# A change to a kernel

A Trainium2 kernel in Tile. Each change is traced through the code before it is run; then its result is given, and at the end why.

## The kernel

This version passes the check below. Parts that the changes do not touch are left out, as marked.

~~~python
from contextlib import ExitStack
from types import SimpleNamespace
import concourse.bass as bass
import concourse.tile as tile
from concourse import mybir
from concourse.masks import make_identity
from concourse._compat import with_exitstack
F32 = mybir.dt.float32
F32R = mybir.dt.float32r
I32 = mybir.dt.int32
AF = mybir.ActivationFunctionType
ALU = mybir.AluOpType
AX = mybir.AxisListType
PSUM = bass.MemoryType.PSUM
P = 128
D = 256
H = 16
HD = 16
HT = 8
G = 4
TG = G * P
# ... lines 22 to 25 left out
FP4_LEAST = 1.25 * FP4_MAGIC
FP4_TIE = 1.0 + 2.0**-22
# ... lines 28 to 54 left out
):
    nc = tc.nc
    NB, S, _ = x.shape
    NG = NB * S // TG
    GB = S // TG
    CB = S // P
    NI = w_gate.shape[0]
    NM = memories.shape[0]
# ... lines 63 to 67 left out
    WP = 88
# ... lines 69 to 72 left out
    xn_pool = ctx.enter_context(tc.tile_pool(name="xn_pool", bufs=1))
    ln_pool = ctx.enter_context(tc.tile_pool(name="ln_pool", bufs=2))
# ... lines 75 to 78 left out
    raw = raw_stack.enter_context(tc.tile_pool(name="raw", bufs=1, side="right"))
# ... lines 80 to 87 left out
    X = []
# ... lines 89 to 111 left out
    mem_d = w_l1.tile([P, 2, NM, HD], F32, name="mem_d")
# ... lines 113 to 134 left out
    nc.gpsimd.affine_select(
        out=blk8, in_=ones[:, 0:HT], pattern=[[-HD, HT]], compare_op=ALU.is_ge, fill=0.0, base=0,
        channel_multiplier=1,
    )
    nc.gpsimd.affine_select(
        out=blk8, in_=blk8, pattern=[[HD, HT]], compare_op=ALU.is_ge, fill=0.0, base=HD - 1,
# ... lines 141 to 143 left out
    nc.vector.tensor_reduce(
        pm, blk8.rearrange("p (h e) -> p e h", e=2), AX.X, ALU.add
    )
    def order_keeper():
        last = {}
        def pin(ins):
            e = ins.ins.engine
            if e in last:
                tc.add_manual_dep(
                    ins.ins, last[e].name,
                    mybir.DependencyInfo(
                        mybir.DependencyClass.NoSync, mybir.DependencyReason.DATA
                    ),
                    reason="order",
                )
# ... lines 159 to 172 stand in the diff
                    r.bitcast(I32), va.bitcast(I32), -0.5, float(RSQRT_SEED), ALU.mult, ALU.add
# ... lines 174 to 180 stand in the diff
            pin(nc.vector.scalar_tensor_tensor(r, h, 1.5, r, ALU.add, ALU.mult))
        return seed, newton, newton, newton, newton
    def statistics(sizes, dues):
        mv = ln_pool.tile([P, NG * G, 2], F32, tag="ln_mv", name="ln_mv")
        lr = ln_pool.tile([P, NG * G], F32, tag="ln_r", name="ln_r")
        lb = ln_pool.tile([P, NG * G], F32, tag="ln_b", name="ln_b")
# ... lines 187 to 203 stand in the diff
            n, span = len(shares), due - begun
# ... lines 205 to 216 stand in the diff
                nc.scalar.activation(
                    dst[:, j, :], X[g][:, j, :], AF.Identity, bias=lb[:, n : n + 1]
# ... lines 219 to 241 stand in the diff
        lo = pool.tile([P, D], F32, tag="b_lo", name="b_lo")
        nc.vector.tensor_tensor(lo, b, hi.bitcast(F32), ALU.subtract)
        top = pool.tile([P, D], F32, tag="b_top", name="b_top")
        nc.vector.tensor_scalar(top, hi.bitcast(F32), ident[:, 0:1], None, ALU.mult)
        nc.vector.scalar_tensor_tensor(rows, lo, ident[:, 1:2], top, ALU.mult, ALU.add)
    def fp4_scale(v, pool, mul):
        vb = v.rearrange("p (b k) -> p b k", k=16)
        np_, nb, _ = vb.shape
        am = pool.tile([P, nb], F32, tag="q_am", name="q_am")[:np_]
        nc.vector.tensor_reduce(am, vb, AX.X, ALU.max, apply_absolute_value=True)
        sc = pool.tile([P, nb], F32, tag="q_sc", name="q_sc")[:np_]
        nc.vector.tensor_scalar(sc, am, -1.0 / 6.0, -1e-12, ALU.mult, ALU.min)
        rs = pool.tile([P, nb], F32, tag="q_rs", name="q_rs")[:np_]
        nc.vector.tensor_scalar(rs, sc, -FP4_TIE, None, ALU.mult)
        nc.vector.reciprocal(rs, rs)
        mul.tensor_tensor(vb, vb, rs[:, :, None].to_broadcast([np_, nb, 16]), ALU.mult)
        return sc
    def fp4_round(v, sc, pool, mul):
        vb = v.rearrange("p (b k) -> p b k", k=16)
        np_, nb, _ = vb.shape
        mg = pool.tile([P, nb * 16], F32, tag="q_mg", name="q_mg")[:np_]
        nc.scalar.activation(mg, v, AF.Abs, scale=FP4_MAGIC)
        nc.vector.scalar_tensor_tensor(v, mg, FP4_LEAST, v, ALU.max, ALU.add)
        nc.vector.scalar_tensor_tensor(v, mg, FP4_LEAST, v, ALU.max, ALU.subtract)
        mul.tensor_tensor(vb, vb, sc[:, :, None].to_broadcast([np_, nb, 16]), ALU.mult)
    def transpose_group(src, dst, psum, tag, both_act=False, pin=lambda ins: ins):
        for k in range(2):
            pt = psum.tile([P, TG], F32, tag=tag, name="pt")
            for j in range(G):
                pin(
                    nc.tensor.transpose(
                        pt[:, j * P : (j + 1) * P], src[:, j, k * P : (k + 1) * P], ident
                    )
                )
            if k == 0 or both_act:
                nc.scalar.copy(dst[:, k, :], pt)
            else:
                pin(nc.vector.tensor_copy(dst[:, k, :], pt))
    def fp4_first(xn, mg, pool):
        v = xn.rearrange("p t d -> p (t d)")
        vb = v.rearrange("p (b k) -> p b k", k=16)
# ... lines 283 to 299 stand in the diff
    with (
        tc.tile_pool(name="prep_ps", bufs=2, space=PSUM, side="right") as prep_ps,
        tc.tile_pool(name="prep_q", bufs=2, side="right") as prep_q,
    ):
        for q in range(2):
            parts = []
            for src, dst in ((wg_n, wg), (wu_n, wu)):
                half = src[:, 4 * q : 4 * q + 4, :].rearrange("p c k -> p (c k)")
                parts.append((src, dst, half, fp4_scale(half, prep_q, nc.gpsimd)))
            for src, dst, half, sc in parts:
                fp4_round(half, sc, prep_q, nc.gpsimd)
                for k in range(2):
                    pt = prep_ps.tile([P, 4, WP], F32, tag="pt", name="pt")
                    for c in range(4):
                        nc.tensor.transpose(
                            pt[:, c, :], src[:, 4 * q + c, k * P : (k + 1) * P], ident[:WP, :WP]
                        )
# ... lines 317 to 326 stand in the diff
        for i, (k0, kn) in enumerate(DCH):
            pt = ps.tile([P, D], F32, tag=tag, name="ptd")
            for c in range(2):
                nc.tensor.transpose(
                    pt[:kn, c * P : (c + 1) * P], wd_n[:, c, k0 : k0 + kn], ident
                )
            nc.scalar.copy(wd[:kn, i, :], pt[:kn, :])
# ... lines 334 to 355 left out
    def prep_decay(prep):
# ... lines 357 to 364 left out
        nc.vector.scalar_tensor_tensor(A0.lng, A0.lng, 0.0, ea, ALU.min, ALU.subtract)
# ... lines 366 to 389 left out
    def prep_ternary(w, raw_w, prep, ps, tag):
# ... lines 391 to 393 left out
        nc.vector.tensor_reduce(
            ab, raw_w.rearrange("p k n -> p (k n)"), AX.X, ALU.add, apply_absolute_value=True
# ... lines 396 to 400 left out
        nc.vector.reciprocal(rc, rc)
        for q in range(2):
# ... lines 403 to 407 left out
            nc.vector.scalar_tensor_tensor(
                w[:, part, :].rearrange("p k n -> p (k n)"), wf, 0.5, lo,
                ALU.is_gt, ALU.subtract,
            )
    memb = w_l1.tile([P, 2, NM, 2, HD], F32, name="memb")
# ... lines 413 to 416 left out
    def prep_memory(prep):
# ... lines 418 to 432 left out
                    nrm_d[:, c, m : m + 1], 1.0, ALU.mult, ALU.mult,
                )
        nc.scalar.activation(gsig, gsig, AF.Sigmoid)
        nc.vector.tensor_scalar(gneg, gsig, -1.0, 1.0, ALU.mult, ALU.add)
        nc.vector.tensor_copy(
# ... lines 438 to 444 stand in the diff
            ps_t = st.enter_context(tc.tile_pool(name="f0_pt", bufs=2, space=PSUM))
            ps_h = st.enter_context(tc.tile_pool(name="f0_ph", bufs=2, space=PSUM))
            ps_o = st.enter_context(tc.tile_pool(name="f0_po", bufs=1, space=PSUM))
# ... lines 448 to 456 stand in the diff
                xts[g] = xn
            def norm_scale(g):
                xn = xts[g]
                xts[g] = (xn, scale(xn.rearrange("p t d -> p (t d)"), lnp, NI + 88))
            def norm_turn(g):
                xn = xts[g][0] if g else xts[g]
                xt = lnp.tile([P, 2, TG], F32, tag="xt", name="xt")
                transpose_group(xn, xt, ps_t, "pt", both_act=True)
                xts[g] = xt
            def scale(v, pool, at):
                vb = v.rearrange("p (b k) -> p b k", k=16)
                _, nb, _ = vb.shape
                am, sp = qp[:, at : at + nb], qp[:, at + nb : at + 2 * nb]
                pin(nc.vector.tensor_reduce(am, vb, AX.X, ALU.max, apply_absolute_value=True))
                pin(nc.vector.tensor_scalar(sp, am, -1.0 / 6.0, -1e-12, ALU.mult, ALU.min))
                rs = pool.tile([P, nb], F32, tag="q_rs", name="q_rs")
                pin(nc.vector.tensor_scalar(rs, sp, -FP4_TIE, None, ALU.mult))
                pin(nc.vector.reciprocal(rs, rs))
                sc = pool.tile([P, nb], F32, tag="q_sc", name="q_sc")
                nc.scalar.copy(sc, sp)
                pin(
                    nc.gpsimd.tensor_tensor(
                        vb, vb, rs[:, :, None].to_broadcast([P, nb, 16]), ALU.mult
                    )
                )
                return sc
            def round_(parts):
                for v, sc, mg in parts:
                    nc.scalar.activation(mg, v, AF.Abs, scale=FP4_MAGIC)
                    for op in (ALU.add, ALU.subtract):
                        pin(
                            nc.vector.scalar_tensor_tensor(v, mg, FP4_LEAST, v, ALU.max, op)
                        )
                    vb = v.rearrange("p (b k) -> p b k", k=16)
                    pin(
                        nc.gpsimd.tensor_tensor(
                            vb, vb, sc[:, :, None].to_broadcast(list(vb.shape)), ALU.mult
                        )
                    )
            def x_part(g):
                xn, sc = xts[g]
                mg = lnp.tile([P, G * D], F32, tag="q_mg", name="q_mg", bufs=1)
                return xn.rearrange("p t d -> p (t d)"), sc, mg
            def hidden(i):
                g, j = divmod(i, G)
                xt = xts[g]
                h = hp.tile([P, NI], F32, tag="h", name="h")
                for q in range(2):
                    cols = slice(q * NHALF, (q + 1) * NHALF)
                    pg = ps_h.tile([P, NHALF], F32, tag="pg", name="pg", bufs=1)
                    pu = ps_h.tile([P, NHALF], F32, tag="pu", name="pu")
                    for w, ps in ((wg, pg), (wu, pu)):
                        for k in range(2):
                            nc.tensor.matmul(
                                ps,
                                lhsT=xt[:, k, j * P : (j + 1) * P],
                                rhs=w[:, k, cols],
                                start=(k == 0),
                                stop=(k == 1),
                            )
                    sg = hp.tile([P, NHALF], F32, tag="sg", name="sg")
                    nc.scalar.activation(sg, pg, AF.Silu)
                    pin(nc.vector.tensor_tensor(h[:, cols], sg, pu, ALU.mult))
                hs[i] = h
            def rounding(i):
                parts = []
                if i % G == 2 and i // G + 1 < NG:
                    parts.append(x_part(i // G + 1))
                if i:
                    parts.append((*hs[i - 1], qp[:, 0:NI]))
                round_(parts)
            def turn(i):
                h, _ = hs.pop(i)
                ht = hp.tile([P, len(DCH), P], F32, tag="ht", name="ht")
                pa = ps_t.tile([P, 4, P], F32, tag="pt", name="pt")
# ... lines 532 to 534 left out
                pb = ps_t.tile([P, 2, P], F32, tag="pt", name="pt")
# ... lines 536 to 540 left out
            def down(i):
                g, j = divmod(i, G)
                ht = hts.pop(i)
                po = ps_o.tile([P, D], F32, tag="po", name="po")
                for c, (_, kn) in enumerate(DCH):
                    nc.tensor.matmul(
                        po,
# ... lines 548 to 552 left out
                pin(
                    nc.vector.scalar_tensor_tensor(
                        X[g][:, j, :], po, 0.5, X[g][:, j, :], ALU.mult, ALU.add
                    )
                )
            def first(i):
# ... lines 559 to 561 left out
                if i < NG * G:
                    hidden(i)
                rounding(i)
                if i < NG * G:
                    hs[i] = (hs[i], scale(hs[i], hp, NI))
                if g + 1 < NG:
                    if j == 0:
                        norm(g + 1)
                    elif j == 1:
                        norm_scale(g + 1)
# ... lines 572 to 579 stand in the diff
                        raw_stack.close()
                        load_a0()
                    elif i == 5:
                        with tc.tile_pool(name="prep_a0", bufs=1) as prep:
                            prep_decay(prep)
                    elif i in (6, 9):
                        w_t, rows = ((w1, w1_t), (w2, w2_t))[i // 9]
                        pool = raw_w_stack.enter_context(tc.tile_pool(name="raw_w", bufs=1))
                        raw_w[0] = pool.tile(list(w_t.shape), F32, name="raw_w")
# ... lines 589 to 591 left out
                    elif i in (8, 11):
                        with tc.tile_pool(name="prep_f1", bufs=1) as prep:
                            prep_ternary((w1, w2)[i // 11], raw_w[0], prep, ps_o, "po")
                        raw_w_stack.close()
                    elif i == 12:
                        with tc.tile_pool(name="prep_m", bufs=1) as prep:
                            prep_memory(prep)
            n = NG * G
            for i in range(n + 3):
                if i <= n:
                    first(i)
                if 0 <= i - 2 < n:
# ... lines 604 to 610 stand in the diff
            tp = st.enter_context(tc.tile_pool(name="f1_t", bufs=4))
            ps_t = st.enter_context(tc.tile_pool(name="f1_pt", bufs=2, space=PSUM))
# ... lines 613 to 626 stand in the diff
                xn = xns.pop(g)
                xh = lnp.tile([P, 2, TG], F32R, tag="xh", name="xh")
                xl = lnp.tile([P, 2, TG], F32R, tag="xl", name="xl")
                for k in range(2):
                    pt = ps_t.tile([P, TG], F32, tag="pt", name="pt")
                    for j in range(G):
                        nc.tensor.transpose(
# ... lines 634 to 644 stand in the diff
                for f in range(NF):
                    ph = ps_h.tile([P, TG], F32, tag="ph", name="ph")
                    for k in range(2):
                        for xt in (xh, xl):
                            nc.tensor.matmul(
                                ph,
                                lhsT=w1[:, k, f * P : (f + 1) * P],
                                rhs=xt[:, k, :],
                                start=(k == 0 and xt is xh),
                                stop=(k == 1 and xt is xl),
                            )
# ... lines 656 to 664 stand in the diff
                for j in range(G):
                    po = ps_o.tile([P, D], F32, tag="po", name="po")
                    nc.tensor.matmul(po, lhsT=ones_r, rhs=b2_r, start=True, stop=False)
                    for f in range(NF):
                        for ht in (hh, hl):
                            nc.tensor.matmul(
                                po,
                                lhsT=ht[:, f, j * P : (j + 1) * P],
                                rhs=w2[:, f, :],
# ... lines 674 to 696 stand in the diff
        rows = slice(32 * r, 32 * r + 32)
        for m in range(2):
            pin(
                nc.tensor.matmul(
                    sc[:, m, :], lhsT=kt[rows, m, :], rhs=qz[rows, m], start=True, stop=True
                )
            )
    def weigh_score(pin, sc, weight, ap):
        at = ap.tile([P, 4, P], F32, tag="at", name="at")
        pin(
            nc.vector.tensor_tensor(
                at, sc.rearrange("p m (e t) -> p (m e) t", e=2), weight, ALU.mult
# ... lines 709 to 711 left out
    def spaced_values(pool):
        out = []
        for n in range(4):
            vz = pool.tile([P, HT, 3, HD], F32, name=f"vz_{n}")
            nc.gpsimd.memset(vz[:, :, 1, :], 0.0)
            out.append(vz)
        return out
    def state_products(pin, kd, vz, pst):
        for m in range(2):
            for r in range(4):
                pin(
                    nc.tensor.matmul(
                        pst[32 * r : 32 * r + 32, m],
# ... lines 725 to 730 left out
    def state_update(pin, pst, before, sp):
        after = sp.tile([P, 2, 2, HD], F32, tag="state", name="state")
        if before is None:
            pin(
                nc.vector.tensor_tensor(
                    after, pst, pm[:, None, :, None].to_broadcast([P, 2, 2, HD]), ALU.mult
                )
            )
        else:
            for e in range(2):
                pin(
                    nc.vector.scalar_tensor_tensor(
                        after[:, :, e, :], pst[:, :, e, :], pm[:, e : e + 1],
                        before[:, :, e, :], ALU.mult, ALU.add,
                    )
                )
        return after
    def recalled(pin, qs, before, py):
        for m in range(2):
            for r in range(4):
                rows = slice(32 * r, 32 * r + 32)
                pin(
                    nc.tensor.matmul(
                        py[rows, m, :],
                        lhsT=before[rows, m].rearrange("p e i -> p (e i)"),
# ... lines 756 to 761 left out
    def weighed(pin, vz, ats, py, begin):
        for m in range(2):
            for e in range(2):
                for r in range(4):
                    pair = vz[:, 4 * m + r].rearrange("p a i -> p (a i)")
                    pin(
                        nc.tensor.matmul(
                            py[32 * r : 32 * r + 32, m, :],
                            lhsT=pair[:, HD * e : HD * e + 2 * HD],
                            rhs=ats[r][:, 2 * m + e, :],
                            start=begin and m == 0 and e == 0,
# ... lines 773 to 775 left out
                    )
    def whole(pin, dst, parts):
        for n, (lhsT, rhs) in enumerate(parts):
            pin(
                nc.tensor.matmul(
# ... lines 781 to 787 stand in the diff
            ap = st.enter_context(tc.tile_pool(name="a0_at", bufs=8))
            sp = st.enter_context(tc.tile_pool(name="a0_s", bufs=3))
            vp = st.enter_context(tc.tile_pool(name="a0_v", bufs=1))
            ps_b = st.enter_context(tc.tile_pool(name="a0_pb", bufs=2, space=PSUM))
# ... lines 792 to 800 stand in the diff
                ln.normalize(xn, g)
                xns[g] = xn
            def norm_turn(g):
                xt = lnp.tile([P, 2, TG], F32, tag="xt", name="xt")
                transpose_group(xns.pop(g), xt, ps_b, "pb", both_act=True, pin=pin)
# ... lines 806 to 808 left out
                proj[g] = (xt, qz, qg, kt)
            def project(g, m, of_q, ps=ps_b, tag="pb"):
                xt, qz, qg, kt = proj[g]
                pp = ps.tile([P, TG], F32, tag=tag, name="pq" if of_q else "pk")
                lo = m * P if of_q else D + m * P
                whole(pin, pp, [(A0.wqkv[:, k, lo : lo + P], xt[:, k, :]) for k in range(2)])
# ... lines 815 to 824 left out
                def decayed():
                    pin(
                        nc.vector.scalar_tensor_tensor(
# ... lines 828 to 830 left out
                            A0.gq[:, m, None, :].to_broadcast([P, G, P]),
                            ALU.add,
# ... lines 833 to 835 left out
                later.append(decayed)
            def settle():
                for do in later:
                    do()
                later.clear()
            def keys(i):
                g, j = divmod(i, G)
                xt, _, _, kt = proj[g]
# ... lines 844 to 876 left out
            for i in range(n + 3):
# ... lines 878 to 886 left out
                if 0 <= a < n:
                    vz, kd = chunk[a]
                    _, qz, qg, kt = proj[a // G]
                    cols = slice(a % G * P, (a % G + 1) * P)
                    scs = []
                    for r in range(4):
                        sc = ps_s.tile([P, 2, 2 * P], F32, tag="sc", name="sc")
                        score_products(pin, kt[:, :, cols], qz[:, :, :, cols], sc, r)
                        scs.append(sc)
                if 0 <= b < n:
                    vz_b, ats, before, qg_b = chunk.pop(b)
                    py = ps_m.tile([P, 2, P], F32, tag="pm", name="py")
                    if before is not None:
                        cols = slice(b % G * P, (b % G + 1) * P)
                        recalled(pin, lambda m: qg_b[:, m, cols], before, py)
                    weighed(pin, vz_b, ats, py, before is None)
                    yt = cp.tile([P, 2, P], F32, tag="yt", name="yt")
                    nc.scalar.copy(yt, py)
                    ys[b] = yt
                if 0 <= a < n:
                    ats = [weigh_score(pin, scs[r], A0.dec[:, r], ap) for r in range(4)]
                    before = state.pop(a, None)
                    if kd is not None:
                        pst = ps_m.tile([P, 2, 2, HD], F32, tag="pm", name="pst")
                        state_products(pin, kd, vz, pst)
                        kept = None
                        if before is not None:
                            kept = sp.tile([P, 2, 2, HD], F32, tag="kept", name="kept")
                            pin(
                                nc.vector.tensor_tensor(
                                    kept, before,
                                    A0.gs[:, :, None, None].to_broadcast([P, 2, 2, HD]),
# ... lines 919 to 921 left out
                        state[i] = state_update(pin, pst, kept, sp)
                    chunk[a] = (vz, ats, before, qg)
                ahead = i < n and g + 1 < NG
                if ahead and j == 0:
                    norm_turn(g + 1)
                if i < n:
                    keys(i)
                    if ahead:
                        project(g + 1, j // 2, j % 2 == 0)
# ... lines 931 to 943 stand in the diff
                    whole(
                        pin, po,
                        [(ones_r, A0.ob2)] + [(yt[:, m, :], A0.ow[:, m, :]) for m in range(2)],
                    )
                    def added(po=po, xc=X[c // G][:, c % G, :]):
# ... lines 949 to 955 stand in the diff
            cp = st.enter_context(tc.tile_pool(name="a1_c", bufs=2))
            ap = st.enter_context(tc.tile_pool(name="a1_at", bufs=5))
            sp = st.enter_context(tc.tile_pool(name="a1_s", bufs=3))
            vp = st.enter_context(tc.tile_pool(name="a1_v", bufs=1))
            ps_s = st.enter_context(tc.tile_pool(name="a1_ps", bufs=4, space=PSUM))
            ps_n = st.enter_context(tc.tile_pool(name="a1_pn", bufs=1, space=PSUM))
# ... lines 962 to 971 stand in the diff
                xn = xn_pool.tile([P, G, D], F32, tag="xn", name="xn")
                ln.normalize(xn, g)
                xns[g] = xn
            def norm_turn(g, banks, both_act=True):
                xt = bp.tile([P, 2, TG], F32, tag="xt", name="xt")
                xn = xns.pop(g)
                for k in range(2):
                    pt = bank(banks[k], [P, TG], "pt")
                    for j in range(G):
                        pin(
                            nc.tensor.transpose(
                                pt[:, j * P : (j + 1) * P], xn[:, j, k * P : (k + 1) * P], ident
                            )
                        )
                    if k == 0 or both_act:
                        nc.scalar.copy(xt[:, k, :], pt)
                    else:
                        pin(nc.vector.tensor_copy(xt[:, k, :], pt))
                sq = bp.tile([P, 2, TG], F32, tag="sq", name="sq")
                sk = bp.tile([P, 2, TG], F32, tag="sk", name="sk")
                proj[g] = (xt, sq, sk)
            def project(g, m, of_q, pp):
                xt, sq, sk = proj[g]
                w, dst = (wq, sq) if of_q else (wkv, sk)
                whole(
                    pin, pp, [(w[:, k, m * P : (m + 1) * P], xt[:, k, :]) for k in range(2)]
# ... lines 998 to 1001 left out
                def elu():
                    pin(
                        nc.vector.scalar_tensor_tensor(
                            dst[:, m, :], pp, 0.0, ee, ALU.max, ALU.add
# ... lines 1006 to 1011 left out
            def running_sum(g, m):
                sk = proj[g][2]
                kc = lnp.tile([P, TG], F32, tag=f"kc_{m}", name="kc", bufs=1)
                pin(
                    nc.vector.tensor_tensor_scan(
                        kc, ones[:, 0:1].to_broadcast([P, TG]), sk[:, m, :],
                        0.0 if g % GB == 0 else carry[m], ALU.mult, ALU.add,
# ... lines 1019 to 1024 left out
            def divisors(g, pr):
                xt, sq, sk = proj[g]
# ... lines 1027 to 1044 left out
            def weigh(b):
# ... lines 1046 to 1049 left out
                wide = [P, 8, NM, 2]
# ... lines 1051 to 1074 left out
                def shares():
# ... lines 1076 to 1097 left out
            def keys(i):
                g, j = divmod(i, G)
                xt, sq, sk = proj[g][:3]
# ... lines 1101 to 1155 left out
            for i in range(n + 5):
# ... lines 1157 to 1159 left out
                if i == 0:
                    waiting = []
                    for u in range(min(GB + 1, NG)):
                        norm_turn(u, (2, 3), False)
                        if u < GB and u + 1 < NG:
                            xns[u + 1] = xn_pool.tile([P, G, D], F32, tag="xn", name="xn")
                        for v in range(G if u < GB else 1):
                            pp = ps_s.tile([P, TG], F32, tag="sc", name="pq" if v % 2 else "pk")
                            waiting.append((project(u, v // 2, v % 2 == 1, pp), u, v))
                            if u < GB and u + 1 < NG:
                                ln.normalize(xns[u + 1], u + 1, v)
                            if len(waiting) > 1 or u == GB:
                                elu, *at_ = waiting.pop(0)
# ... lines 1173 to 1175 left out
                        if u:
                            if waiting and waiting[0][1] == u - 1:
                                waiting.pop(0)[0]()
# ... lines 1179 to 1197 left out
                        scs[r] = ps_s.tile([P, 2, 2 * P], F32, tag="sc", name="sc")
                        score_products(pin, sk[:, :, cols], qz, scs[r], r)
                def remembered(r):
                    if 0 <= b < n:
                        pmos[r] = bank(r, [P, 2, NM * 2 * HD], "pmo")
                        memory_products(b, r, pmos[r])
                def weigh_one(r):
                    if 0 <= a < n:
                        ats[r] = weigh_score(
                            pin, scs[r], tri[:, None, :].to_broadcast([P, 4, P]), ap
# ... lines 1208 to 1221 left out
                if 0 <= b < n:
# ... lines 1223 to 1228 left out
                    nt = cp.tile([P, 2, P], F32, tag="nt", name="nt")
                    nc.scalar.copy(nt, py)
                    chunk[b] = (nt, mo, rw_b)
                if 0 <= a < n:
                    psd = bank(1, [P, 64 + NR + 32], "psd")
                    pst = psd[:, 0:64].rearrange("p (m e i) -> p m e i", m=2, e=2)
                    if kd is not None:
                        state_products(pin, kd, vz, pst)
                divide = j == 3 and t < NG
                if divide:
                    divisors(t, bank(3, [P, TG], "pr"))
                if 0 <= a < n:
                    rt = proj[a // G][3]
                    pin(
                        nc.tensor.transpose(
                            psd[:, 64 : 64 + NR + 32], rt[:, a % G * P : (a % G + 1) * P],
                            ident[: NR + 32, : NR + 32],
                        )
# ... lines 1247 to 1261 stand in the diff
                    mixing[2]()
                weigh_one(3)
                if 0 <= d < n:
                    y = ys.pop(d).rearrange("p (m h) i -> p m (h i)", m=2)
                    pt = bank(0 if divide else 3, [P, 2, P], "pyt")
                    for m in range(2):
                        pin(nc.tensor.transpose(pt[:, m, :], y[:, m, :], ident))
                    yt = cp.tile([P, 2, P], F32, tag="yt", name="yt")
                    nc.scalar.copy(yt, pt)
                    ys[d] = yt
# ... lines 1272 to 1278 stand in the diff
                    elif i % CB == 1:
                        mixing[3]()
                last = t + 1 if j == 3 else t
                elu = None
                if i < n and last < NG:
                    m, of_q = (j + 1) % 4 // 2, j % 2 == 0
                    elu = project(last, m, of_q, bank(2, [P, TG], "pq" if of_q else "pk"))
                    if not of_q:
                        held["sum"] = (last, m)
                if 0 <= c < n:
                    nt, mo_c, rw_c = chunk.pop(c)
# ... lines 1290 to 1292 left out
                    y = cp.tile([P, H, HD], F32, tag="y", name="y")
                    pin(
                        nc.vector.tensor_tensor(
                            y, pn.rearrange("p m (h i) -> p (m h) i", i=HD),
                            rw_c[:, NR:NQ, None].to_broadcast([P, H, HD]), ALU.mult,
# ... lines 1298 to 1300 left out
                    for m in range(NM):
                        nc.gpsimd.tensor_tensor(
                            yv, yv, mo_c[:, :, :, m, :].rearrange("p r c n -> p c r n"), ALU.add
# ... lines 1304 to 1308 left out
                if 0 <= a < n:
                    chunk[a] = (vz, [ats[r] for r in range(4)], before, rw)
                if 0 <= e < n:
                    yt = ys.pop(e)
                    po = bank(1, [P, D], "po")
                    whole(pin, po, [(yt[:, m, :], wo[:, m, :]) for m in range(2)])
                if i < n and i % CB == 0:
                    mixing[1](bank(0, [P, NR], "pl"))
                if i < n and j == 2 and t + 1 < NG:
                    norm_turn(t + 1, (3, 0))
                if i < n:
                    keys(i)
                if elu:
                    elu()
                if 0 <= e < n:
                    xe = X[e // G][:, e % G, :]
# ... lines 1325 to 1345 stand in the diff
    from concourse.bass_utils import run_bass_kernel_spmd
    def turned(name):
        return np.ascontiguousarray(np.asarray(inputs[name]).T)
    x = np.ascontiguousarray(inputs["L0_attn_x"])
    gamma = np.ascontiguousarray(inputs["L0_attn_gamma_raw"])
    given = {
# ... lines 1352 to 1357 left out
        "gamma_rep": np.repeat(gamma, HD),
# ... lines 1359 to 1375 left out
    for name, a in given.items():
        a = np.ascontiguousarray(a)
        arrays[f"in_{name}"] = a
        args[name] = nc.dram_tensor(
            f"in_{name}", a.shape, mybir.dt.from_np(a.dtype), kind="ExternalInput"
        ).ap()
    out = nc.dram_tensor("out_0", x.shape, F32, kind="ExternalOutput").ap()
# ... lines 1383 to 1386 left out
~~~

## The check

Each version is built for the chip and then run in the instruction-level simulator with its race detector on. The run must end, and the outputs must be finite and agree with the reference within bounds. A version can fail by a data race, a semaphore race, a deadlock, NaN or inf, wrong values, a read of memory that it has not written, or a refusal by the build. The simulator fills memory that was never written with NaN and refuses most reads of bytes that still belong to an earlier tile. Tile gives a tile its slot at its first write; tiles of one tag take their slots in the order in which the code first writes them, while other ready work may be reordered; a deadlock over slots is found when the kernel is built.

## Change 1, to the kernel above

~~~diff
--- before.py
+++ after.py
@@ -159,14 +159,15 @@
             last[e] = ins.ins
             return ins
         return pin
-    def tile_stats(xt, mv, pin):
+    pin = order_keeper()
+    def tile_stats(xt, mv):
         st = ln_pool.tile([P, 6], F32, tag="ln_s1", name="ln_s1")
         pin(nc.vector.bn_stats(out=st, in_=xt))
         pin(nc.vector.bn_aggr(out=mv, in_=st))
     def norm_terms(mv, r, b):
         n = mv.shape[1]
         va = ln_pool.tile([P, n], F32, tag="ln_va", name="ln_va", bufs=1)
-        def seed(pin):
+        def seed():
             pin(nc.vector.tensor_scalar(va, mv[:, :, 1], LN_EPS, None, ALU.add))
             pin(
                 nc.vector.tensor_scalar(
@@ -174,7 +175,7 @@
                 )
             )
             pin(nc.vector.tensor_scalar(b, mv[:, :, 0], -1.0, None, ALU.mult))
-        def newton(pin):
+        def newton():
             h = ln_pool.tile([P, n], F32, tag="ln_h", name="ln_h")
             pin(nc.vector.scalar_tensor_tensor(h, r, -0.5, va, ALU.mult, ALU.mult))
             pin(nc.vector.tensor_tensor(h, h, r, ALU.mult))
@@ -187,17 +188,20 @@
         def work(g0, size):
             out = []
             for n in range(G * g0, G * (g0 + size)):
-                out.append(lambda pin, n=n: tile_stats(X[n // G][:, n % G, :], mv[:, n, :], pin))
+                out.append(lambda n=n: tile_stats(X[n // G][:, n % G, :], mv[:, n, :]))
             n = slice(G * g0, G * (g0 + size))
             terms = []
-            def term(k, pin):
+            def term(k):
                 if not terms:
                     terms.extend(norm_terms(mv[:, n, :], lr[:, n], lb[:, n]))
-                terms[k](pin)
-            return out + [lambda pin, k=k: term(k, pin) for k in range(5)]
+                terms[k]()
+            return out + [lambda k=k: term(k) for k in range(5)]
         first, plan = [], {}
         begun = g0 = 0
         for size in sizes:
+            size = min(size, NG - g0)
+            if size <= 0:
+                break
             shares, due = work(g0, size), dues[g0]
             if due <= begun:
                 first += shares
@@ -205,12 +209,9 @@
             for u in range(begun, due):
                 plan[u] = shares[(u - begun) * n // span : (u + 1 - begun) * n // span]
             begun, g0 = due, g0 + size
-        def start():
-            for share in first:
-                share(lambda ins: ins)
-        def advance(u, pin=lambda ins: ins):
+        def advance(u):
             for share in plan.get(u, ()):
-                share(pin)
+                share()
         def normalize(dst, g, only=None):
             for j in range(G) if only is None else (only,):
                 n = G * g + j
@@ -219,23 +220,29 @@
                 )
                 nc.scalar.activation(dst[:, j, :], dst[:, j, :], AF.Copy, scale=lr[:, n : n + 1])
         return SimpleNamespace(
-            mv=mv, lr=lr, start=start, advance=advance, normalize=normalize
+            mv=mv, lr=lr, first=first, advance=advance, normalize=normalize
         )
     NT = NG * G
     PLANS = {
-        "fp4": ((1, 1, 4, 4, 4, 2), [max(0, G * (g - 1)) for g in range(NG)]),
-        "decay": ((1, 1, 2, 4, 4, 4), [max(0, G * g - 5) for g in range(NG)]),
-        "ternary": ((1, 1, 2, 4, 4, 4), list(range(NG))),
+        "fp4": ((2, 4, 4, 4, 2), [max(0, G * (g - 1)) for g in range(NG)]),
+        "decay": ((2, 2, 4, 4, 4), [max(0, G * g - 5) for g in range(NG)]),
+        "ternary": ((2, 2, 4, 4, 4), list(range(-1, NG - 1))),
         "memory": (
-            (1, 1, 1, 2, 2, 3, 4, 2), [max(0, G * (g - GB) - 3) for g in range(NG)]
+            (GB + 1, 2, 3, 4, NG), [max(0, G * (g - GB) - 3) for g in range(NG)]
         ),
     }
-    def begin(kind):
-        ln = statistics(*PLANS[kind])
-        ln.start()
-        xn = xn_pool.tile([P, G, D], F32, tag="xn", name="xn")
-        ln.normalize(xn, 0)
-        return ln, xn
+    begun = {}
+    def begin(kind, left):
+        if kind not in begun:
+            ln = statistics(*PLANS[kind])
+            begun[kind] = [ln, list(ln.first)]
+        ln, shares = begun[kind]
+        for _ in range(-(-len(shares) // left)):
+            shares.pop(0)()
+        if left == 1:
+            xn = xn_pool.tile([P, G, D], F32, tag="xn", name="xn")
+            ln.normalize(xn, 0)
+            begun[kind] = (ln, xn)
     def bias_rows(b, rows, pool):
         hi = pool.tile([P, D], F32R, tag="b_hi", name="b_hi")
         nc.vector.tensor_copy(hi, b)
@@ -283,17 +290,19 @@
         nb = G * D // 16
         wide = [P, nb, 16]
         am = pool.tile([P, nb], F32, tag="q0_am", name="q_am")
-        nc.vector.tensor_reduce(am, vb, AX.X, ALU.max, apply_absolute_value=True)
+        pin(nc.vector.tensor_reduce(am, vb, AX.X, ALU.max, apply_absolute_value=True))
         sc = pool.tile([P, nb], F32, tag="q0_sc", name="q_sc")
-        nc.vector.tensor_scalar(sc, am, -1.0 / 6.0, -1e-12, ALU.mult, ALU.min)
+        pin(nc.vector.tensor_scalar(sc, am, -1.0 / 6.0, -1e-12, ALU.mult, ALU.min))
         rs = pool.tile([P, nb], F32, tag="q0_rs", name="q_rs")
-        nc.vector.tensor_scalar(rs, sc, -FP4_TIE, None, ALU.mult)
-        nc.vector.reciprocal(rs, rs)
+        pin(nc.vector.tensor_scalar(rs, sc, -FP4_TIE, None, ALU.mult))
+        pin(nc.vector.reciprocal(rs, rs))
         nc.gpsimd.tensor_tensor(vb, vb, rs[:, :, None].to_broadcast(wide), ALU.mult)
         nc.scalar.activation(mg, v, AF.Abs, scale=FP4_MAGIC)
-        for op in (ALU.add, ALU.subtract):
-            nc.vector.scalar_tensor_tensor(v, mg, FP4_LEAST, v, ALU.max, op)
-        nc.gpsimd.tensor_tensor(vb, vb, sc[:, :, None].to_broadcast(wide), ALU.mult)
+        def round_it():
+            for op in (ALU.add, ALU.subtract):
+                pin(nc.vector.scalar_tensor_tensor(v, mg, FP4_LEAST, v, ALU.max, op))
+            nc.gpsimd.tensor_tensor(vb, vb, sc[:, :, None].to_broadcast(wide), ALU.mult)
+        return round_it
     wg = w_f0.tile([P, 2, NI], F32, name="wg")
     wu = w_f0.tile([P, 2, NI], F32, name="wu")
     wd = w_f0.tile([P, len(DCH), D], F32, name="wd")
@@ -317,10 +326,10 @@
                     nc.scalar.copy(
                         dst[:, k, q * NHALF : (q + 1) * NHALF], pt.rearrange("p c n -> p (c n)")
                     )
-    first_begun = begin("fp4")
+    begin("fp4", 1)
     fp4_first(
-        first_begun[1], raw.tile([P, G * D], F32, tag="q0_mg", name="q_mg"), raw
-    )
+        begun["fp4"][1], raw.tile([P, G * D], F32, tag="q0_mg", name="q_mg"), raw
+    )()
     def prep_down(ps, tag):
         for c in range(2):
             fp4_round(wd_n[:, c, :], fp4_scale(wd_n[:, c, :], raw, nc.vector), raw, nc.gpsimd)
@@ -438,7 +447,7 @@
             gsr.rearrange("p r c e -> p c r e"),
             gsig.rearrange("p (c r e) -> p c r e", c=2, e=2),
         )
-    def ffn_fp4(prepare, begun, bridge):
+    def ffn_fp4(prepare, after):
         with ExitStack() as st:
             lnp = st.enter_context(tc.tile_pool(name="f0_ln", bufs=2))
             hp = st.enter_context(tc.tile_pool(name="f0_h", bufs=3))
@@ -448,9 +457,8 @@
             ps_q = st.enter_context(tc.tile_pool(name="f0_pq", bufs=1, space=PSUM))
             xts, hs, hts = {}, {}, {}
             raw_w_stack, raw_w = ExitStack(), {}
-            ln, xts[0] = begun
+            ln, xts[0] = begun.pop("fp4")
             qp = ps_q.tile([P, 1024], F32, name="qp")
-            pin = order_keeper()
             def norm(g):
                 xn = xn_pool.tile([P, G, D], F32, tag="xn", name="xn")
                 ln.normalize(xn, g)
@@ -572,8 +580,8 @@
                     elif j == 3:
                         norm_turn(g + 1)
                 ln.advance(i)
-                if i == NT - 3:
-                    bridge()
+                if NT - 18 <= i < NT - 2:
+                    begin(after, NT - 2 - i)
                 if prepare:
                     if i == 0:
                         prep_down(ps_t, "pt")
@@ -604,7 +612,7 @@
                     turn(i - 2)
                 if 0 <= i - 3 < n:
                     down(i - 3)
-    def ffn_ternary(last, begun, bridge):
+    def ffn_ternary(last, after=None):
         with ExitStack() as st:
             lnp = st.enter_context(tc.tile_pool(name="f1_ln", bufs=2))
             hp = st.enter_context(tc.tile_pool(name="f1_h", bufs=2))
@@ -613,14 +621,16 @@
             ps_h = st.enter_context(tc.tile_pool(name="f1_ph", bufs=4, space=PSUM))
             ps_o = st.enter_context(tc.tile_pool(name="f1_po", bufs=2, space=PSUM))
             xns, xts, hs = {}, {}, {}
-            ln, xns[0] = begun
+            ln, xns[0] = begun.pop("ternary")
             def norm(g):
                 xn = xn_pool.tile([P, G, D], F32, tag="xn", name="xn")
                 for j in range(G):
                     n = G * g + j
-                    nc.vector.tensor_scalar(
-                        xn[:, j, :], X[g][:, j, :], ln.mv[:, n, 0:1], ln.lr[:, n : n + 1],
-                        ALU.subtract, ALU.mult,
+                    pin(
+                        nc.vector.tensor_scalar(
+                            xn[:, j, :], X[g][:, j, :], ln.mv[:, n, 0:1], ln.lr[:, n : n + 1],
+                            ALU.subtract, ALU.mult,
+                        )
                     )
                 xns[g] = xn
             def norm_turn(g):
@@ -634,11 +644,13 @@
                             pt[:, j * P : (j + 1) * P], xn[:, j, k * P : (k + 1) * P], ident
                         )
                     nc.scalar.copy(xh[:, k, :], pt)
-                    nc.vector.tensor_tensor(
-                        xl[:, k, :], pt, xh[:, k, :].bitcast(F32), ALU.subtract
+                    pin(
+                        nc.vector.tensor_tensor(
+                            xl[:, k, :], pt, xh[:, k, :].bitcast(F32), ALU.subtract
+                        )
                     )
                 xts[g] = (xh, xl)
-            def hidden(g):
+            def hidden(g, between):
                 xh, xl = xts.pop(g)
                 hh = hp.tile([P, NF, TG], F32R, tag="hh", name="hh")
                 hl = hp.tile([P, NF, TG], F32R, tag="hl", name="hl")
@@ -656,9 +668,13 @@
                     hf = tp.tile([P, TG], F32, tag="hf", name="hf")
                     nc.scalar.activation(hf, ph, AF.Gelu, bias=b1c[:, f : f + 1])
                     nc.scalar.copy(hh[:, f, :], hf)
-                    nc.vector.tensor_tensor(
-                        hl[:, f, :], hf, hh[:, f, :].bitcast(F32), ALU.subtract
-                    )
+                    pin(
+                        nc.vector.tensor_tensor(
+                            hl[:, f, :], hf, hh[:, f, :].bitcast(F32), ALU.subtract
+                        )
+                    )
+                    if f < len(between):
+                        between[f]()
                 hs[g] = (hh, hl)
             def down(g):
                 hh, hl = hs.pop(g)
@@ -674,23 +690,29 @@
                                 start=False,
                                 stop=(f == NF - 1 and ht is hl),
                             )
-                    nc.vector.scalar_tensor_tensor(
-                        X[g][:, j, :], po, 0.5, X[g][:, j, :], ALU.mult, ALU.add
+                    pin(
+                        nc.vector.scalar_tensor_tensor(
+                            X[g][:, j, :], po, 0.5, X[g][:, j, :], ALU.mult, ALU.add
+                        )
                     )
                     if last and g == NG - 1:
                         nc.sync.dma_start(out=out_v[g][:, j, :], in_=X[g][:, j, :])
                 if last and g < NG - 1:
                     nc.sync.dma_start(out=out_v[g], in_=X[g])
             for g in range(NG + 2):
+                between = []
                 if g < NG:
                     norm_turn(g)
-                    ln.advance(g)
                     if g + 1 < NG:
-                        norm(g + 1)
-                    elif bridge:
-                        bridge()
+                        between.append(lambda: norm(g + 1))
+                    between.append(lambda: ln.advance(g))
+                    if after and g >= NG - 6:
+                        between.append(lambda: begin(after, NG - g))
                 if 0 <= g - 1 < NG:
-                    hidden(g - 1)
+                    hidden(g - 1, between)
+                else:
+                    for do in between:
+                        do()
                 if 0 <= g - 2 < NG:
                     down(g - 2)
     def score_products(pin, kt, qz, sc, r):
@@ -781,7 +803,7 @@
                     dst, lhsT=lhsT, rhs=rhs, start=n == 0, stop=n == len(parts) - 1
                 )
             )
-    def attn_decay(begun, bridge):
+    def attn_decay(after):
         with ExitStack() as st:
             lnp = st.enter_context(tc.tile_pool(name="a0_ln", bufs=2))
             cp = st.enter_context(tc.tile_pool(name="a0_c", bufs=2))
@@ -792,9 +814,8 @@
             ps_s = st.enter_context(tc.tile_pool(name="a0_ps", bufs=4, space=PSUM))
             ps_m = st.enter_context(tc.tile_pool(name="a0_pm", bufs=2, space=PSUM))
             xns, proj, state, chunk, ys = {}, {}, {}, {}, {}
-            ln, xns[0] = begun
+            ln, xns[0] = begun.pop("decay")
             vzs = spaced_values(vp)
-            pin = order_keeper()
             later = []
             def norm(g):
                 xn = xn_pool.tile([P, G, D], F32, tag="xn", name="xn")
@@ -931,13 +952,15 @@
                     if j == 3 and g + 2 < NG:
                         norm(g + 2)
                     ln.advance(i)
-                if i == n - 4:
-                    bridge()
-                if i == n - 2:
+                if n - 16 <= i < n - 4:
+                    begin(after, n - 4 - i)
+                if i == n - 3:
                     mg = lnp.tile([P, 2, TG], F32, tag="kt", name="mg")
-                    fp4_first(
-                        bridged["fp4"][1], mg.rearrange("p k n -> p (k n)"), cp
-                    )
+                    round_it = fp4_first(
+                        begun["fp4"][1], mg.rearrange("p k n -> p (k n)"), cp
+                    )
+                if i == n - 1:
+                    round_it()
                 if 0 <= c < n:
                     yt = ys.pop(c)
                     po = ps_m.tile([P, D], F32, tag="pm", name="po")
@@ -949,7 +972,7 @@
                         pin(nc.vector.tensor_tensor(xc, po, xc, ALU.add))
                     later.insert(0, added)
             settle()
-    def attn_memory(begun, bridge):
+    def attn_memory(after):
         with ExitStack() as st:
             lnp = st.enter_context(tc.tile_pool(name="a1_ln", bufs=2))
             bp = st.enter_context(tc.tile_pool(name="a1_b", bufs=GB + 2))
@@ -962,10 +985,9 @@
             xns, proj, sums, mix, state, chunk, ys = {}, {}, {}, {}, {}, {}, {}
             ksum, carry = {}, {}
             vzs = spaced_values(vp)
-            ln, xns[0] = begun
+            ln, xns[0] = begun.pop("memory")
             NR = 4 * 2 * NM * 2
             NQ = NR + H
-            pin = order_keeper()
             def bank(n, shape, name):
                 return ps_n.tile(shape, F32, tag=f"b{n}", name=name)
             def norm(g):
@@ -1247,15 +1269,15 @@
                     )
                     before = state.pop(a, None)
                     if kd is not None:
-                        after = sp.tile([P, 2, 2, HD], F32, tag="state", name="state")
+                        grown = sp.tile([P, 2, 2, HD], F32, tag="state", name="state")
                         for e_ in range(2):
                             nc.scalar.activation(
-                                after[:, :, e_, :], pst[:, :, e_, :], AF.Copy,
+                                grown[:, :, e_, :], pst[:, :, e_, :], AF.Copy,
                                 scale=pm[:, e_ : e_ + 1],
                             )
                         if before is not None:
-                            nc.gpsimd.tensor_tensor(after, after, before, ALU.add)
-                        state[i] = after
+                            nc.gpsimd.tensor_tensor(grown, grown, before, ALU.add)
+                        state[i] = grown
                     rw = cp.tile([P, NQ], F32, tag="rw", name="rw", bufs=4)
                     pin(nc.vector.reciprocal(rw, psd[:, 64 : 64 + NQ]))
                 if i < n and i % CB == 1:
@@ -1272,7 +1294,7 @@
                 if "sum" in held:
                     running_sum(*held.pop("sum"))
                 if i < n:
-                    ln.advance(i, pin)
+                    ln.advance(i)
                     if i % CB == 0:
                         mixing = weigh(i // CB)
                         mixing[0]()
@@ -1325,21 +1347,16 @@
                     pin(nc.vector.tensor_tensor(xe, po, xe, ALU.add))
                 if i < n and j == 1 and t + 1 < NG:
                     norm(t + 1)
-                if i == n - 2:
-                    bridge()
-    bridged = {}
-    def bridge(kind):
-        def go():
-            bridged[kind] = begin(kind)
-        return go
-    ffn_fp4(True, first_begun, bridge("decay"))
-    attn_decay(bridged["decay"], bridge("fp4"))
+                if n - 14 <= i < n - 2:
+                    begin(after, n - 2 - i)
+    ffn_fp4(True, "decay")
+    attn_decay("fp4")
     a0_stack.close()
-    ffn_fp4(False, bridged["fp4"], bridge("ternary"))
+    ffn_fp4(False, "ternary")
     f0_stack.close()
-    ffn_ternary(False, bridged["ternary"], bridge("memory"))
-    attn_memory(bridged["memory"], bridge("ternary"))
-    ffn_ternary(True, bridged["ternary"], None)
+    ffn_ternary(False, "memory")
+    attn_memory("ternary")
+    ffn_ternary(True)
 def kernel(**inputs):
     import numpy as np
     import concourse.bacc as bacc
~~~

### Trace

1. The diff, hunk by hunk.
- `pin = order_keeper()` becomes one chain for the whole kernel. `tile_stats`, `seed` and `newton` drop their `pin` argument.
- `work` builds argument-free shares. The size loop gains `size = min(size, NG - g0)` and a break.
- `start` goes; `first` is exported; `advance(u)` takes only `u`.
- `PLANS` gets new sizes, and ternary dues become `list(range(-1, NG - 1))`.
- `begin(kind, left)` spreads the `first` shares over several trips, using dict `begun`. Tags touched include `ln_mv`, `ln_r`, `ln_b` (2 slots), `ln_va` (1 slot), `xn` (1 slot).
- `fp4_first` is split in two, returning `round_it`.
- `ffn_fp4`, `ffn_ternary`, `attn_decay` and `attn_memory` take `after` and call `begin` in windows. Ternary vector work is pinned, with `between` closures run inside `hidden`.
- In `attn_memory` the tile `after` is renamed `grown`.

2. Sizes. The old fp4 plan sums to 1+1+4+4+4+2 = 16, and all the old plans do the same, which fits NG = 16, NT = 64. The old memory plan, with single groups first, suggests GB = 2. The new sizes `(2, 4, 4, 4, 2)` and `(2, 2, 4, 4, 4)` also sum to 16. The clamp leaves them unchanged.

3. Names. `statistics` assigns `begun = g0 = 0`, which is local to it, so the outer dict is not disturbed. `begin` tests `kind not in begun`, and each phase pops its kind at entry, so the second fp4 and ternary start fresh. With `begin("fp4", 1)` the range is 13 pops, computed once before popping, followed by `normalize`. Does the memory phase's tile shadow the parameter `after`? No: the tile is now `grown`. The naming holds.

4. Can the one-slot `ln_va` lock up? The new phase's seed would have to fall between the old phase's seed and its last newton. fp4: works fall due at 0, 4, 20, 36, 52. The last one, 8 statistics + 5 terms = 13 shares over u = 36..51, puts share 8 (seed) at u = 47 and share 12 at u = 51. The decay window opens at i = 46 with left 16: one share per trip, so 8 statistics in trips 46..53 and the seed at i = 54. That is after 51, so the old `va` has had its last pinned reader. Decay: works end at u = 42, and the window opens at 48. The phase after it is clear too.

5. Ternary into memory: the last ternary work has 16 + 5 = 21 shares at u = 7..10, and u = 10 takes shares 15..20, which hold all five terms. `begin("memory", 6)` comes after `advance(10)` in `between` and pops ceil(17/6) = 3 statistics only. Memory with GB = 2 has dues 1, 9, 21, 37, before its window at 50. No slot cycle appears.

6. `left == 1` must occur exactly once. fp4: i = 61 gives 1. Decay: i = 59. Memory: i = 61. Ternary: g = 15. Each runs `normalize` into `xn`. The early statistics read X[0], X[1] (and X[2] for memory), whose updates are far back in the code by then. In attn_decay, `fp4_first` at i = 61 follows the normalize at 59, and `round_it` at 63 follows it. The scratch `mg` stays live in a `kt` slot, with no later group to project. That closes.

7. Now the plan loop with the new dues. The lines in order are `if due <= begun:` / `first += shares`, then `n, span = len(shares), due - begun`, then `for u in range(begun, due): plan[u] = ...`, then `begun, g0 = due, g0 + size`. Counting the hunk puts `first += shares` at old line 203, `n, span` at 204 and the loop at 205, so there is no `continue`, and `begun` takes the value of `due` even for a first work.

8. fp4, decay and memory dues are floored by `max(0, ...)`, so `begun` stays 0 there. Does ternary stay at 0? `dues[0]` is -1. Trip one: size 2, due -1, -1 <= 0, so the 13 shares go to `first`; `range(0, -1)` is empty; then `begun = -1`, g0 = 2.

9. Trip two: size 2, due = dues[2] = 1, span = 1 - (-1) = 2. The loop runs u = -1 and u = 0. `plan[-1] = shares[0:6]` and `plan[0] = shares[6:13]`. Who runs `plan[-1]`? `first` does not hold it. `advance(u)` uses `plan.get(u, ())` on a dict, and ffn_ternary calls `ln.advance(g)` for g = 0..15. No printed call passes -1. Six shares never run: the `tile_stats` for n = 8..13, meaning group 2 and half of group 3.

10. What reads those columns? `advance(0)` runs shares 6..12: statistics for n = 14 and 15, then term 0. That calls `norm_terms(mv[:, 8:16, :], ...)`, whose seed does `tensor_scalar(va, mv[:, :, 1], LN_EPS, ...)` over all eight columns. Columns 8..13 of this `ln_mv` tile have no writer: `bn_aggr(out=mv, ...)` in those shares is the only one. `norm(2)` at g = 1 reads `ln.mv[:, 8, 0:1]` too.

11. What do the bytes hold? `ln_mv` rotates two slots: fp4, decay, fp4, ternary. The ternary tile reuses decay's slot, so columns 8..13 still hold the decay tile's statistics. The simulator refuses such a read before any wrong value reaches an output.

12. Remaining places, briefly. The lambdas over `g` in `between` run in the same trip, so late binding gives the right g. At g = 0 the `else` branch runs them, and `norm(1)` uses columns 4..7, which `first` wrote. The added pins are in code order on VectorE and are NoSync edges only; data waits are still generated for real dependences. New operands are the same instructions as before, on the same memories.

13. Forecast: no build-time deadlock or refusal shows in the traced plans. The lost `plan[-1]` is certain on every schedule, and its first reader is the seed in `advance(0)` of the first ternary phase. The expected failure is a read of bytes in `ln_mv` never written under this tile.

Verdict before the run: it reads memory that it has not written, or goes out of bounds (chance of passing: 3 in 100).

### Result

The version read memory that it had not written, or went out of bounds.

~~~text
RuntimeError: Attempt to read data for sbuf tensor ln_mv_13226 (id: 1758) accessed memory that's potentially conflicting with
  - ln_mv_3522 (line 185, id: 545)
~~~

## Trying a fix

Steps 8 to 11 find it: `ln_mv_13226` is the ternary tile with unwritten columns, and `ln_mv_3522` (line 185, id 545) likely the decay tile earlier in that slot. A repair must keep ternary's `begun` at 0; flooring its dues does so, as the other plans already do.

~~~diff
--- before.py
+++ after.py
@@ -227,5 +227,5 @@
         "fp4": ((2, 4, 4, 4, 2), [max(0, G * (g - 1)) for g in range(NG)]),
         "decay": ((2, 2, 4, 4, 4), [max(0, G * g - 5) for g in range(NG)]),
-        "ternary": ((2, 2, 4, 4, 4), list(range(-1, NG - 1))),
+        "ternary": ((2, 2, 4, 4, 4), [max(0, g - 1) for g in range(NG)]),
         "memory": (
             (GB + 1, 2, 3, 4, NG), [max(0, G * (g - GB) - 3) for g in range(NG)]
~~~

Dues[0] becomes 0, so the first work leaves `begun` at 0 and the second puts all 13 shares into `plan[0]`, before `norm(2)` at g = 1. Later works still end at u = 2, 6 and 10, ahead of norms 4, 8 and 12. No tile is added, and `ln_va` is seeded again only after its last newton. The remaining risk is a fault in the single pin chain or the `between` order that this read hid. Chance of passing: 85 in 100.

The patched version passed the check.

The pass confirms that with `dues[0]` at 0 the six lost `tile_stats` run, and it bears out the single pin chain and the `between` order as far as the check goes; the patched version was not run on a chip. The patch cures the fault. Keeping `begun` at 0 is one repair and not the only one: by the code, a call of `ln.advance(-1)` ahead of the loop in `ffn_ternary` would run the six shares too (not run). Among the ternary dues only entry 0 changes, so the earlier due times of the change are kept. The other printed plans already have the floor.

## Why change 1 failed

Every share that `plan` files has to sit under an index that `advance` is called with. The rule comes from the loop in `statistics`: each work spreads from the last `begun`, which takes the value of `due` even when the work went to `first`. Before the change `list(range(NG))` gave a first due of 0.

By the code a chip would be harmed: group 2 and the first two row tiles of group 3 would be normalized with stale statistics of an earlier X (not run).

The trace in hindsight. The forecast was right. Step 9 decided it, on the update that step 7 quotes and step 8 follows; steps 10 and 11 carry it to the first reader and the stale slot. Step 2 infers NG = 16 and GB = 2 from plan sizes. Step 12 passes the `between` closures without asking whether NF is at least 3, which `if f < len(between)` inside the f loop requires when three are queued; NF is not printed. The message confirms a read of `ln_mv` bytes that conflict with an earlier `ln_mv` tile. The patched version, which changes only the ternary dues, settles the doubts on `ln_va`, the windows and the closures as far as the check goes.

To carry over. When a change shifts the due times of a spread-out schedule, run the planning loop by hand from its first work and confirm that every key it fills lies in the range of indices the callers pass, negative keys included.
